# A change to a kernel

A Trainium2 kernel in raw Bass. Each change is traced through the code before it is run; then its result is given, and at the end why.

## The inputs

From the reference program:

~~~python
kernel_name = 'mk_flamingo_gated_d1_seqx_r4_4fb9d1'
~~~

The reference program's inputs, by name, type and shape:

~~~text
x: float32 [4, 1024, 256]
ctx_1024: float32 [4, 154, 256]
mask_BxS2_bk0: bool [4, 154]
g_xattn: float32 [1]
g_ffn: float32 [1]
L0_xattn_W_Q: float32 [256, 256]
L0_xattn_b_Q: float32 [256]
L0_xattn_W_K: float32 [256, 256]
L0_xattn_b_K: float32 [256]
L0_xattn_W_V: float32 [256, 256]
L0_xattn_b_V: float32 [256]
L0_xattn_W_O: float32 [256, 256]
L0_xattn_b_O: float32 [256]
L0_ffn_w_gate: int32 [768, 256]
L0_ffn_w_up: int32 [768, 256]
L0_ffn_w_down: int32 [256, 768]
~~~

## The kernel

This version passes the check below. Parts that the changes do not touch are left out, as marked.

~~~python
from contextlib import ExitStack
import concourse.bass as bass
from concourse import mybir
ALU = mybir.AluOpType
ACT = mybir.ActivationFunctionType
AX = mybir.AxisListType
F32 = mybir.dt.float32
F16 = mybir.dt.float16
I32 = mybir.dt.int32
U8 = mybir.dt.uint8
P = 128
EPS = 1e-5
WEIGHT_SCALE = 1.0 / 127.0
BATCH, SEQ, DIM = 4, 1024, 256
# ... lines 15 to 17 left out
HIDDEN = 768
CHUNK = 512
TILES = CHUNK // P
CHUNKS = BATCH * SEQ // CHUNK
PER_BATCH = SEQ // CHUNK
DT = DIM // P
HT = HIDDEN // P
# ... lines 25 to 39 left out
EXP_SCALE = 1.0 / (QK_SCALE * QK_SCALE * DH ** 0.5)
NARROW_MAX = 127.0
X_SCALE = 1024.0
# ... lines 43 to 46 left out
def flamingo_block(nc, x, ctx_t, mask, g_xattn, g_ffn, w_q, b_q, w_k, b_k, w_v, b_v, w_o, b_o,
# ... lines 48 to 50 left out
    with ExitStack() as ctx:
        def sb(name, shape, dtype=F32, stack=ctx):
            return stack.enter_context(nc.sbuf_tensor(name, shape, dtype))
        def sem(name, stack=ctx):
            return stack.enter_context(nc.semaphore(name))
        x_sb = sb("x_sb", [P, CHUNKS * TILES, DIM])
        ident = sb("ident", [P, P])
        ffn_gate = sb("ffn_gate", [P, 1])
        wi_gu = sb("wi_gu", [P, DT, 2, HIDDEN], I32)
        wi_d = sb("wi_d", [P, HT, DIM], I32)
        stats = sb("stats", [P, TILES, 6])
        mean_var = sb("mean_var", [P, TILES, 2])
        var_eps = sb("var_eps", [P, TILES])
        minus_half = sb("minus_half", [P, TILES])
        eps = sb("eps", [P, TILES])
# ... lines 66 to 71 stand in the diff
        narrow_flag = sb("narrow_flag", [1, 1], I32)
# ... lines 73 to 85 stand in the diff
                             mean_var, var_eps, eps, minus_half, rstd, xh, xh_t)
def first(n):
    return isinstance(n, int) and n == 0
def inverse_deviation(pool, n, stats_done, pool_step, var_eps, mean_var, eps, minus_half, rstd):
    pool.wait_ge(stats_done, n + 1)
    pool.tensor_tensor(var_eps[:], mean_var[:, :, 1], eps[:], ALU.add).then_inc(pool_step, 1)
    pool.wait_ge(pool_step, 2 * n + 1)
    pool.tensor_tensor(rstd[:], var_eps[:], minus_half[:], ALU.pow).then_inc(pool_step, 1)
def row_stats(dve, n, x_sb, stats, mean_var, stats_step, stats_done, normed, waiter):
    if not first(n):
        dve.wait_ge(normed, n)
    for t in range(TILES):
        last = dve.bn_stats(stats[:, t, :], x_sb[:, (TILES * n + t) % (TILES * CHUNKS), :])
    last.then_inc(stats_step, 1)
    dve.wait_ge(stats_step, n + 1)
    dve.tensor_copy(waiter[:], stats[:, 0, 0:1])
    for t in range(TILES):
        last = dve.bn_aggr(mean_var[:, t, :], stats[:, t, :])
    last.then_inc(stats_done, 1)
def normalise_rows(dve, n, x_sb, xh, mean_var, rstd, pool_step, xt_psum, normed):
    dve.wait_ge(pool_step, 2 * n + 2)
    if not first(n):
        dve.wait_ge(xt_psum, DT * n)
    for t in range(TILES):
        last = dve.tensor_scalar(xh[:, t, :], x_sb[:, TILES * n + t, :], mean_var[:, t, 0:1],
# ... lines 111 to 117 stand in the diff
    def a_sem(name):
        return sem(name, st)
    wq = a_sb("wq", [P, DT, DIM])
# ... lines 121 to 130 left out
    ctx2 = a_sb("ctx2", [P, DT, BATCH, 2, KEYS])
    mask_u8 = a_sb("mask_u8", [P, BATCH, KEYS], U8)
# ... lines 133 to 153 left out
    w_wide = a_sb("w_wide", [P, 2])
    ones_col = a_sb("ones_col", [P, 1])
    w_count = a_sb("w_count", [1, 1])
# ... lines 157 to 164 left out
    mx_bank = [bank(f"mx_bank{i}") for i in range(3)]
    st_bank = [bank(f"st_bank{i}") for i in range(2)]
# ... lines 167 to 204 left out
    xt_psum = a_sem("xt_psum")
    xt_sb = a_sem("xt_sb")
# ... lines 207 to 215 left out
    mxt_sb = a_sem("mxt_sb")
    max_stacked = a_sem("max_stacked")
    w_converted = a_sem("w_converted")
# ... lines 219 to 224 stand in the diff
    pv_psum = a_sem("pv_psum")
    pv_sb = a_sem("pv_sb")
    nt_psum = a_sem("nt_psum")
    rec_done = a_sem("rec_done")
    att_done = a_sem("att_done")
    at_psum = a_sem("at_psum")
# ... lines 231 to 240 stand in the diff
    def all_chunks(engine, chunk):
        with engine.Fori(0, BATCH - 1) as b:
            for j in range(PER_BATCH):
                chunk(b * PER_BATCH + j, b, j)
        for j in range(PER_BATCH):
            chunk((BATCH - 1) * PER_BATCH + j, BATCH - 1, j)
# ... lines 247 to 250 left out
    def peeled(b):
        return isinstance(b, int)
    with nc.Block() as block:
        @block.sync
        def _(sp):
# ... lines 256 to 259 left out
            sp.dma_start(wk[:], rows(w_k)).then_inc(k_params, 16)
            for t in range(DT):
                sp.dma_start(ctx2[:, t, :, 0, :], keys_t[:, t]).then_inc(k_params, 16)
            sp.dma_start(bk[:], b_k).then_inc(k_params, 16)
            sp.dma_start(wq[:], rows(w_q)).then_inc(q_params, 16)
            sp.dma_start(bq[:], b_q).then_inc(q_params, 16)
            sp.dma_start(x_sb[:, TILES:2 * TILES, :], x_rows[:, TILES:2 * TILES, :]).then_inc(x_second, 16)
            def bounce_q(n, parity, i, t):
                part, done, bounced = ((q_hi, q_hi_done, q_hi_bounced), (q_lo, q_lo_done, q_lo_bounced))[i]
                sp.wait_ge(done, DT * n + t + 1)
                sp.dma_start(q_scratch[parity, i, P * t:P * t + P, :], part[:, t, :]).then_inc(bounced[t], 16)
            def stack_half(n, parity, t):
                for block_row, i, bounced in ((0, 0, q_hi_bounced), (32, 0, q_hi_bounced), (64, 1, q_lo_bounced)):
                    sp.wait_ge(bounced[t], 16 * n + 16)
                    sp.dma_start(q_stack[block_row:block_row + 32, parity, HALF_PAIRS * t:HALF_PAIRS * (t + 1), :],
                                 q_scratch[parity, i, P * t:P * t + P, :].rearrange("(a d) n -> d a n", d=32)
                                 ).then_inc(q_stacked[t], 16)
            def stack_q(n, parity):
                bounce_q(n, parity, 0, 0)
                bounce_q(n, parity, 1, 0)
                bounce_q(n, parity, 0, 1)
                stack_half(n, parity, 0)
                bounce_q(n, parity, 1, 1)
                stack_half(n, parity, 1)
# ... lines 284 to 308 left out
            sp.dma_start(wv[:], rows(w_v)).then_inc(v_params, 16)
# ... lines 310 to 315 left out
            stack_half(0, 0, 0)
            bounce_q(0, 0, 0, 1)
            bounce_q(0, 0, 1, 1)
            for block_row, i in ((0, 0), (32, 1), (64, 0)):
                stack_k(1, block_row, i)
            stack_half(0, 0, 1)
            sp.dma_start(wo[:], rows(w_o)).then_inc(o_params, 16)
            sp.dma_start(bv[:], b_v).then_inc(o_params, 16)
            for g, gate in enumerate((g_xattn, g_ffn)):
                sp.dma_start(gates[:, g:g + 1], wide(gate).broadcast_to([P, 1])).then_inc(gate_params, 16)
            sp.dma_start(bo[:], wide(b_o).broadcast_to([P, DIM])).then_inc(gate_params, 16)
            sp.dma_start(x_sb[:, 2 * TILES:3 * TILES, :], x_rows[:, 2 * TILES:3 * TILES, :]).then_inc(x_third, 16)
            sp.wait_ge(v_step, 4)
            sp.wait_ge(v_fixed, 4)
            sp.wait_ge(zeroed, 2)
# ... lines 331 to 338 stand in the diff
            sp.dma_start(wi_d[:], rows(w_down_t)).then_inc(weights_loaded, 16)
            def chunk(c, b, j):
                moves_v = j == PER_BATCH - 1 and not peeled(b)
# ... lines 342 to 344 left out
                if not (peeled(b) and j == PER_BATCH - 1):
# ... lines 346 to 348 left out
                if not peeled(b):
                    stack_q(c + 2, j)
            all_chunks(sp, chunk)
        @block.gpsimd
        def _(pool):
            pool.dma_start(mask_u8[:], mask.unsqueeze(0).broadcast_to([P, BATCH, KEYS])).then_inc(mask_loaded, 16)
            pool.memset(ident[:], 0.0).then_inc(pool_init, 1)
            pool.memset(minus_half[:], -0.5).then_inc(pool_init, 1)
            pool.memset(eps[:], EPS).then_inc(pool_init, 1)
# ... lines 358 to 369 left out
            for r in range(2):
                pool.dma_start(k_stack[MAX_ROW + r:MAX_ROW + r + 1, :, :, :, r * KEYS:r * KEYS + KEYS]
                               .rearrange("q t b a k -> q (t b a) k"),
                               unit_row[0:1, :].unsqueeze(1).broadcast_to([1, BATCH * PAIRS, KEYS])).then_inc(fixed_rows, 16)
            pool.dma_start(q_stack[MASK_ROW:MASK_ROW + 1, :, :, :].rearrange("q s a n -> q (s a) n"),
                           mask_ones[0:1, :].unsqueeze(1).broadcast_to([1, 2 * PAIRS, CHUNK])).then_inc(fixed_rows, 16)
# ... lines 376 to 386 left out
            def normalise_x(n):
                pool.wait_ge({1: x_second, 2: x_third}.get(n, x_rest) if isinstance(n, int) else x_rest, 16)
                pool.wait_ge(pool_step, 2 * n + 2)
                pool.wait_ge(xt_psum, DT * n)
                rows_n = x_sb[:, bass.ds(TILES * (0 if isinstance(n, int) and n == CHUNKS else n), TILES), :]
                pool.tensor_tensor(xh[:], rows_n,
                                   mean_var[:, :, 0:1].broadcast_to([P, TILES, DIM]), ALU.subtract).then_inc(centred, 1)
                pool.wait_ge(centred, n)
                pool.tensor_tensor(xh[:], xh[:], rstd[:].unsqueeze(2).broadcast_to([P, TILES, DIM]),
                                   ALU.mult).then_inc(normed, 1)
# ... lines 397 to 427 left out
            pool.wait_ge(weights_loaded, 48)
            pool.tensor_copy(w_gu16[:], wi_gu[:]).then_inc(w_converted, 1)
            pool.tensor_copy(w_d16[:], wi_d[:]).then_inc(w_converted, 1)
            with pool.Fori(0, CHUNKS - 3) as c:
                prepare(c + 3)
            inverse_deviation(pool, CHUNKS, stats_done, pool_step, var_eps, mean_var, eps, minus_half, rstd)
            normalise_x(CHUNKS)
        @block.scalar
        def _(act):
            act.sem_inc(exp_done, CREDIT["exp_done"])
            act.sem_inc(pv_sb, CREDIT["pv_sb"])
# ... lines 439 to 441 left out
            act.wait_ge(params_ready, 2)
            def xt_copy(n, t):
# ... lines 444 to 450 stand in the diff
                    act.wait_ge(q_hi_bounced[t], 16 * n)
                act.activation(q_hi[:, t, :], work[t][:, :], ACT.Identity, bias=bq[:, t:t + 1]).then_inc(q_hi_done, 1)
            def exp_tile(c, i):
# ... lines 454 to 457 left out
                act.activation(probs[0:n, i % (2 * ST_PER_GROUP), :], st_bank[i % 2][0:n, :], ACT.Exp,
                               scale=EXP_SCALE).then_inc(exp_done, 1)
            def pv_copy(c, g):
                act.wait_ge(pv_psum, GROUPS * c + (g + 1 + CREDIT["pv_psum"]))
                act.wait_ge(nt_psum, GROUPS * c + (g - 1 + CREDIT["nt_psum"]))
                act.copy(ou[:, g % 2, :], pv_bank[:, :]).then_inc(pv_sb, 1)
            def at_copy(c, t):
                act.wait_ge(at_psum, DT * c + (t + 1 + CREDIT["at_psum"]))
                act.wait_ge(o_psum, 2 * c + CREDIT["o_psum"])
                act.copy(att_t[:, t, :], (work[1], mx_bank[2])[t][:, :]).then_inc(at_sb, 1)
            def prepare_q(n):
                for t in range(DT):
                    xt_copy(n, t)
                for t in range(DT):
                    q_copy(n, t)
            def v_copies(b):
                for part, (tile, r) in enumerate(PV_PARTS):
# ... lines 475 to 477 left out
                    act.activation(v_all[0:m, b, :, part, 0, :], heads, ACT.Copy,
                                   scale=head_rows[0:m, r:r + 1] if tile == 1 else 1.0).then_inc(v_step, 1)
            def mask_rows_of(t):
                act.wait_ge(mask_step, 4)
                act.wait_ge(k_zeroed, 1)
                for b in range(BATCH):
                    last = act.copy(k_stack[MASK_ROW:MASK_ROW + 1, t, b, :, :].rearrange("q a (r k) -> q (a r) k", r=2),
# ... lines 485 to 487 left out
            prepare_q(0)
            mask_rows_of(1)
            act.wait_ge(pool_init, 7)
# ... lines 491 to 501 stand in the diff
            act.activation(att_gate[:], gates[:, 0:1], ACT.Tanh).then_inc(gates_tanh, 1)
            act.activation(ffn_gate[:], gates[:, 1:2], ACT.Tanh).then_inc(gates_tanh, 1)
            for t in range(DT):
                last = act.copy(bv_wide[:, t, :], bv[:, t:t + 1].broadcast_to([P, P]))
            last.then_inc(bv_ready, 1)
            act.wait_ge(gates_tanh, 2)
            act.activation(wo[:], wo[:], ACT.Copy, scale=att_gate[:, 0:1]).then_inc(wo_ready, 1)
# ... lines 509 to 511 left out
            def chunk(c, b, j):
# ... lines 513 to 517 left out
                last_chunk = peeled(b) and j == PER_BATCH - 1
                if not peeled(b):
                    for t in range(DT):
# ... lines 521 to 526 stand in the diff
                    exp_tile(c + 1, 0)
                    exp_tile(c + 1, 1)
                if not peeled(b):
                    q_copy(c + 2, 1)
                if not last_chunk:
                    exp_tile(c + 1, 2)
                    exp_tile(c + 1, 3)
                at_copy(c, 1)
                if not last_chunk:
                    exp_tile(c + 1, 4)
                    exp_tile(c + 1, 5)
            all_chunks(act, chunk)
        @block.vector
        def _(dve):
            dve.sem_inc(mx_reduced, CREDIT["mx_reduced"])
            dve.sem_inc(x1_done, CREDIT["x1_done"])
            def chunk_stats(n):
                row_stats(dve, n, x_sb, stats, mean_var, stats_step, stats_done, normed, waiter)
            def chunk_norm(n):
                normalise_rows(dve, n, x_sb, xh, mean_var, rstd, pool_step, xt_psum, normed)
            dve.wait_ge(x_first, 16)
            chunk_stats(0)
# ... lines 549 to 551 left out
            dve.tensor_reduce(some_valid[:], mask_f[:], AX.X, ALU.min).then_inc(mask_step, 1)
            dve.wait_ge(mask_step, 2)
            dve.tensor_scalar(some_valid[:], some_valid[:], -QK_SCALE, QK_SCALE, ALU.mult, ALU.add).then_inc(mask_step, 1)
# ... lines 555 to 560 left out
            def split_k(t):
# ... lines 562 to 572 left out
                dve.tensor_tensor(k_lo[:, t], k_f[:, t], k_hi[:, t], ALU.subtract).then_inc(k_split, 1)
            def q_low(n, t):
# ... lines 575 to 577 left out
                dve.scalar_tensor_tensor(q_lo[:, t, :], work[t][:, :], bq[:, t:t + 1], q_hi[:, t, :],
                                         ALU.add, ALU.subtract).then_inc(q_lo_done, 1)
# ... lines 580 to 584 left out
            def max_tile(n, m):
# ... lines 586 to 588 left out
                dve.wait_ge(mx_psum, MX * n + m + 1)
                dve.tensor_reduce(neg_max[:, t, 2 * p:2 * p + 2],
                                  mx_bank[m % 3][:, 0:PAIR_KEYS].rearrange("q (r k) -> q r k", r=2),
                                  AX.X, ALU.max, negate=True).then_inc(mx_reduced, 1)
            def max_copy(n):
# ... lines 594 to 596 left out
                dve.tensor_scalar(neg_max_t[:, :], mx_bank[0][0:HEADS, :], 1.0 / MAX_UNIT, None,
                                  ALU.mult).then_inc(mxt_sb, 1)
            def normalise(c, g):
# ... lines 600 to 605 left out
                dve.tensor_tensor(dst, src[:, :, :, 0, :], rec[:, g % 2].unsqueeze(3).broadcast_to([P, TILES, 4, DH]),
                                  ALU.mult).then_inc(att_done, 1)
# ... lines 608 to 613 left out
            for m in range(MX):
                max_tile(0, m)
                if m in Q1_LOW_AT:
                    q_low(1, Q1_LOW_AT.index(m))
# ... lines 618 to 620 left out
            dve.scalar_tensor_tensor(bo[:], bo[:], att_gate[:, 0:1], pv_bank[:, 0:DIM], ALU.mult,
                                     ALU.add).then_inc(bo_ready, 1)
            dve.wait_ge(x_third, 16)
            chunk_stats(2)
            def chunk(c, b, j):
                last_chunk = peeled(b) and j == PER_BATCH - 1
                if last_chunk:
                    dve.wait_ge(weights_loaded, 48)
                    dve.tensor_reduce(w_top[:, 0:1], wi_gu[:].rearrange("p t w n -> p (t w n)"), AX.X,
                                      ALU.max, apply_absolute_value=True)
                    dve.tensor_reduce(w_top[:, 1:2], wi_d[:].rearrange("p t n -> p (t n)"), AX.X,
# ... lines 632 to 641 stand in the diff
                            max_tile(c + 1, m)
                    if g >= 2:
                        normalise(c, g - 2)
                if not last_chunk:
                    max_copy(c + 1)
                normalise(c, 2)
                if not peeled(b):
                    dve.wait_ge(x_rest, 16)
# ... lines 650 to 656 stand in the diff
        @block.tensor
        def _(pe):
            pe.sem_inc(pv_psum, CREDIT["pv_psum"])
            pe.sem_inc(nt_psum, CREDIT["nt_psum"])
            pe.sem_inc(at_psum, CREDIT["at_psum"])
            pe.sem_inc(o_psum, CREDIT["o_psum"])
            def x_transposes(n, t):
# ... lines 664 to 670 stand in the diff
                for k in range(DT):
                    last = pe.matmul(work[t][:, :], wq[:, k, P * t:P * t + P], xh_t[:, k, :],
                                     start=(k == 0), stop=(k == DT - 1))
                last.then_inc(q_psum, 1)
            def max_scores(n, b, parity, m):
                t, p = max_place(m)
                if m % (MX // DT) == 0:
                    pe.wait_ge(q_stacked[m // (MX // DT)], 16 * STACK_DMAS * (n + 1))
                    if m == 0 and not first(n):
                        pe.wait_ge(mxt_sb, n)
                before = m - 3 if m >= 3 else (MX - 2, MX - 1, MX - 3)[m] - MX
                pe.wait_ge(mx_reduced, MX * n + (before + 1 + CREDIT["mx_reduced"]))
                pe.matmul(mx_bank[m % 3][:, 0:PAIR_KEYS], q_stack[0:MAX_ROW, parity, p, P * t:P * t + P],
                          k_stack[0:MAX_ROW, p // HALF_PAIRS, b, p % HALF_PAIRS, :], start=True, stop=True).then_inc(mx_psum, 1)
            def max_transposes(n):
                pe.wait_ge(mx_reduced, MX * n + (MX + CREDIT["mx_reduced"]))
# ... lines 687 to 689 left out
            def scores(c, b, parity, i):
                if i == 0:
                    pe.wait_ge(max_stacked, 16 * 2 * (c + 1))
                tile, p = i % 3, i // 3
                m = TILE_ROWS[tile]
                pe.wait_ge(exp_done, ST_PER_CHUNK * c + (i - 1 + CREDIT["exp_done"]))
                pe.matmul(st_bank[i % 2][0:m, :], k_stack[:, p // HALF_PAIRS, b, p % HALF_PAIRS, ROWS * tile:ROWS * tile + m],
                          q_stack[:, parity, p, :], start=True, stop=True).then_inc(st_psum, 1)
# ... lines 698 to 713 left out
            def norm_transposes(c, g):
                pe.wait_ge(pv_sb, GROUPS * c + (g + 1 + CREDIT["pv_sb"]))
                for i in range(TILES):
                    last = pe.transpose(nt_bank[g][:, P * i:P * i + P], ou[:, g % 2, P * i:P * i + P], ident[:])
                last.then_inc(nt_psum, 1)
            def att_transposes(c, t):
                pe.wait_ge(att_done, GROUPS * c + 2 * t + 2)
                for i in range(TILES):
                    last = pe.transpose((work[1], mx_bank[2])[t][:, P * i:P * i + P], att[:, i, P * t:P * t + P], ident[:])
                last.then_inc(at_psum, 1)
            def out_project(c, u, k):
                if k:
                    pe.wait_ge(at_sb, DT * c + DT)
                for i in range(2):
                    q0 = P * (2 * u + i)
                    last = pe.matmul(work[u][:, DIM * i:DIM * i + DIM], att_t[:, k, q0:q0 + P], wo[:, k, :],
# ... lines 730 to 737 stand in the diff
                    keys = ctx2[:, :, b, :, :].rearrange("p t r k -> p t (r k)")
                    for k in range(DT):
                        last = pe.matmul(v_banks[tile][0:m, 0:DIM], keys[:, k, ROWS * tile:ROWS * tile + m], wv[:, k, :],
                                         start=(k == 0), stop=(k == DT - 1))
                    last.then_inc(v_psum, 1)
            def k_project(t):
                for half in range(2):
                    if t:
                        pe.wait_ge(k_step, half + 1)
                    for k in range(DT):
                        last = pe.matmul(st_bank[half][:, 0:PAIR_KEYS], wk[:, k, P * t:P * t + P],
                                         ctx2[:, k, 2 * half:2 * half + 2, 0, :], start=(k == 0), stop=(k == DT - 1))
                    last.then_inc(k_psum, 1)
            def first_maxes(m0, m1):
                for m in range(m0, m1):
                    if m % (MX // DT) == 0:
                        pe.wait_ge(k_stacked[m // (MX // DT)], 16 * K_STACK_DMAS)
                        pe.wait_ge(mask_rows, m // (MX // DT) + 1)
                    max_scores(0, 0, 0, m)
# ... lines 757 to 759 left out
            for t in range(DT):
                x_transposes(0, t)
# ... lines 762 to 767 left out
            v_project(0)
            v_project(1)
            pe.wait_ge(fixed_rows, 16 * FIXED_ROW_DMAS)
            first_maxes(0, 9)
# ... lines 772 to 787 stand in the diff
            for k in range(DT):
                last = pe.matmul(pv_bank[:, 0:DIM], bv_wide[:, k, :], wo[:, k, :], start=(k == 0), stop=(k == DT - 1))
            last.then_inc(bo_psum, 1)
            max_transposes(0)
            for i in range(ST_PER_GROUP):
                scores(0, 0, 0, i)
            pe.wait_ge(mxt_sb, 1)
            pe.wait_ge(bo_ready, 1)
            pe.wait_ge(zeroed, 3)
            def chunk(c, b, j):
# ... lines 798 to 807 stand in the diff
                    def maxes(count):
                        for _ in range(count):
                            if order and not last_chunk:
                                max_scores(n, nb, nj, order.pop(0))
                    for s in range(2):
                        scores(c, b, j, i + 2 * s)
                        maxes(1)
                        scores(c, b, j, i + 2 * s + 1)
# ... lines 816 to 818 left out
                    scores(c, b, j, i + 4)
                    maxes(1)
                    scores(c, b, j, i + 5)
# ... lines 822 to 825 left out
                    maxes(MX)
                values(c, b, GROUPS - 1, 0)
                if not last_chunk:
# ... lines 829 to 831 left out
                if not peeled(b):
                    for t in range(DT):
                        x_transposes(c + 2, t)
                att_transposes(c, 0)
                values(c, b, GROUPS - 1, 1)
# ... lines 837 to 850 stand in the diff
                    pe.wait_ge(q_lo_done, DT * (c + 2) + 1)
# ... lines 852 to 862 stand in the diff
                    scores(n, nb, nj, 5)
                out_project(c, 1, 1)
            all_chunks(pe, chunk)
def feed_forward(nc, st, sb, sem, out_rows, x_sb, ident, ffn_gate, wi_gu, wi_d, stats, mean_var,
                 var_eps, eps, minus_half, rstd, xh, xh_t):
    def f_sb(name, shape, dtype=F32):
        return sb(name, shape, dtype, st)
    def f_sem(name):
        return sem(name, st)
    w_gu = f_sb("w_gu", [P, DT, 2, HIDDEN])
    w_d = f_sb("w_d", [P, HT, DIM])
    waiter = f_sb("f_waiter", [P, 1])
    silu = f_sb("silu", [P, 2, CHUNK])
    hidden = f_sb("hidden", [P, 2, HT, CHUNK])
# ... lines 877 to 879 left out
    xt_bank = [bank(f"xt_bank{i}") for i in range(2)]
# ... lines 881 to 888 left out
    xt_psum = f_sem("f_xt_psum")
    xt_sb = f_sem("f_xt_sb")
# ... lines 891 to 904 left out
    with nc.Block() as block:
        @block.sync
        def _(sp):
# ... lines 908 to 912 left out
            sp.wait_ge(stored, 16 * CHUNKS)
        @block.gpsimd
        def _(pool):
            pool.sem_inc(pool_step, 2)
            with pool.Fori(0, CHUNKS - 1) as c:
                inverse_deviation(pool, c + 1, stats_done, pool_step, var_eps, mean_var, eps, minus_half, rstd)
# ... lines 919 to 928 stand in the diff
                    act.wait_ge(gate_psum, HT * c + h + 1)
                    if not (first(c) and h < 2):
                        act.wait_ge(hidden_done, HT * c + h - 1)
# ... lines 932 to 934 left out
        def _(dve):
            dve.sem_inc(y_done, Y_CREDIT)
            for done in (stats_step, stats_done, normed):
                dve.sem_inc(done, 1)
            dve.tensor_scalar(w_d[:], wi_d[:], WEIGHT_SCALE, None, ALU.mult).then_inc(w_ready, 1)
            def chunk_stats(n):
                row_stats(dve, n, x_sb, stats, mean_var, stats_step, stats_done, normed, waiter)
            def chunk_norm(n):
                normalise_rows(dve, n, x_sb, xh, mean_var, rstd, pool_step, xt_psum, normed)
            def residual(c, u):
                dve.wait_ge(down_psum, 2 * c + u + 1)
                rows = x_sb[:, bass.ds(TILES * c + 2 * u, 2), :]
                dve.scalar_tensor_tensor(rows, down_bank[u][:, :].rearrange("q (t d) -> q t d", t=2),
                                         ffn_gate[:, 0:1], rows, ALU.mult, ALU.add).then_inc(y_done, 1)
            def chunk(c, parity):
                last_chunk = isinstance(c, int) and c == CHUNKS - 1
# ... lines 951 to 953 left out
                for h in range(HT):
                    dve.wait_ge(up_psum, HT * c + h + 1)
                    dve.wait_ge(silu_done, HT * c + h + 1)
                    dve.tensor_tensor(hidden[:, parity, h, :], up_bank[h % 2][:, :], silu[:, h % 2, :],
                                      ALU.mult).then_inc(hidden_done, 1)
# ... lines 959 to 966 left out
        def _(pe):
            pe.wait_ge(w_ready, 2)
            def x_transposes(n):
                if not first(n):
                    pe.wait_ge(normed, n + 1)
                for t in range(DT):
                    if not first(n):
                        pe.wait_ge(xt_sb, DT * n)
                    for i in range(TILES):
                        last = pe.transpose(xt_bank[t][:, P * i:P * i + P], xh[:, i, P * t:P * t + P], ident[:])
                    last.then_inc(xt_psum, 1)
            def gate_up(c, h):
                if not (first(c) and h < 2):
                    pe.wait_ge(hidden_done, HT * c + h - 1)
                for which, (banks, done) in enumerate(((gate_bank, gate_psum), (up_bank, up_psum))):
                    for k in range(DT):
                        last = pe.matmul(banks[h % 2][:, :], w_gu[:, k, which, P * h:P * h + P], xh_t[:, k, :],
                                         start=(k == 0), stop=(k == DT - 1))
                    last.then_inc(done, 1)
            def down(c, parity, u):
                pe.wait_ge(hidden_done, HT * c + HT)
                pe.wait_ge(y_done, 2 * c + (u - 1 + Y_CREDIT))
                for i in range(2):
                    q0 = P * (2 * u + i)
                    for h in range(HT):
# ... lines 992 to 998 stand in the diff
                    gate_up(c, h)
                    if h == 1 and not first(c):
                        for u in range(2):
                            down(c - 1, 1 - parity, u)
                if isinstance(c, int) and c == CHUNKS - 1:
                    for u in range(2):
                        down(c, parity, u)
                else:
# ... lines 1007 to 1020 stand in the diff
    h_lo = f_sb("h_lo", [P, 2, HT, CHUNK], F16)
    out_gate = f_sb("out_gate", [P, 1])
    def bank(name):
        return st.enter_context(nc.psum_tensor("n_" + name, [P, 512], F32))
    xt_bank = [bank(f"xt_bank{i}") for i in range(2)]
# ... lines 1026 to 1033 left out
    xt_psum = f_sem("xt_psum")
    xt_hi_done = f_sem("xt_hi_done")
    xt_lo_done = f_sem("xt_lo_done")
# ... lines 1037 to 1041 left out
    h_lo_done = f_sem("h_lo_done")
# ... lines 1043 to 1046 left out
    def loop(engine, chunk):
# ... lines 1048 to 1051 left out
        chunk(CHUNKS - 1, (CHUNKS - 1) % 2)
    with nc.Block() as block:
        @block.sync
        def _(sp):
# ... lines 1056 to 1060 left out
            sp.wait_ge(stored, 16 * CHUNKS)
        @block.gpsimd
        def _(pool):
            pool.sem_inc(pool_step, 2)
            with pool.Fori(0, CHUNKS - 1) as c:
# ... lines 1066 to 1071 stand in the diff
                    act.wait_ge(xt_psum, DT * n + t + 1)
                    if not (isinstance(n, int) and n < 2) and t == 0:
                        act.wait_ge(up_psum, HT * (n - 1))
                    act.activation(xt_hi[:, parity, t, :], xt_bank[t][:, :], ACT.Copy, scale=X_SCALE).then_inc(xt_hi_done, 1)
            def high(c, parity, h):
                act.wait_ge(hidden_done, HT * c + h + 1)
# ... lines 1078 to 1084 stand in the diff
                    if not (first(c) and h < 2):
                        act.wait_ge(hidden_done, HT * c + h - 1)
                    act.activation(silu[:, h % 2, :], gate_bank[h % 2][:, :], ACT.Silu,
                                   scale=WEIGHT_SCALE / X_SCALE).then_inc(silu_done, 1)
                    if h >= 1:
                        high(c, parity, h - 1)
                    if h == 2 and not (isinstance(c, int) and c == CHUNKS - 1):
                        x_high(c + 1, 1 - parity)
                high(c, parity, HT - 1)
            loop(act, chunk)
        @block.vector
        def _(dve):
# ... lines 1097 to 1102 stand in the diff
                normalise_rows(dve, n, x_sb, xh, mean_var, rstd, pool_step, xt_psum, normed)
            def x_low(n, parity):
                for t in range(DT):
                    dve.wait_ge(xt_hi_done, DT * n + t + 1)
                    dve.scalar_tensor_tensor(xt_lo[:, parity, t, :], xt_bank[t][:, :], X_SCALE, xt_hi[:, parity, t, :],
                                             ALU.mult, ALU.subtract).then_inc(xt_lo_done, 1)
            def low(c, parity, h):
                dve.wait_ge(h_hi_done, HT * c + h + 1)
                dve.tensor_tensor(h_lo[:, parity, h, :], hidden[:, h % 2, :], h_hi[:, parity, h, :],
                                  ALU.subtract).then_inc(h_lo_done, 1)
            def residual(c, u):
                dve.wait_ge(down_psum, 2 * c + u + 1)
# ... lines 1115 to 1122 stand in the diff
                    dve.wait_ge(up_psum, HT * c + h + 1)
                    dve.wait_ge(silu_done, HT * c + h + 1)
                    if not (first(c) and h < 2):
                        dve.wait_ge(h_lo_done, HT * c + h - 1)
# ... lines 1127 to 1133 stand in the diff
                    if h == 1 and not last_chunk:
                        chunk_norm(c + 1)
                    if h in (3, 4) and not first(c):
                        residual(c - 1, h - 3)
                    if h == 2 and not last_chunk:
                        x_low(c + 1, 1 - parity)
                low(c, parity, HT - 1)
                if last_chunk:
# ... lines 1142 to 1145 left out
        def _(pe):
            def x_transposes(n):
                if not first(n):
                    pe.wait_ge(normed, n + 1)
                for t in range(DT):
                    if not first(n):
                        pe.wait_ge(xt_lo_done, DT * n)
                    for i in range(TILES):
                        last = pe.transpose(xt_bank[t][:, P * i:P * i + P], xh[:, i, P * t:P * t + P], ident[:])
                    last.then_inc(xt_psum, 1)
            def gate_up(c, parity, h):
                if not (first(c) and h < 2):
                    pe.wait_ge(hidden_done, HT * c + h - 1)
                for which, (banks, done) in enumerate(((gate_bank, gate_psum), (up_bank, up_psum))):
                    for part in (xt_hi, xt_lo):
                        for k in range(DT):
                            last = pe.matmul(banks[h % 2][:, :], w_gu[:, k, which, P * h:P * h + P], part[:, parity, k, :],
# ... lines 1163 to 1179 stand in the diff
                pe.wait_ge(xt_lo_done, DT * c + DT)
                for h in range(HT):
                    gate_up(c, parity, h)
                    if h == 2 and not last_chunk:
                        x_transposes(c + 1)
                    if h in (1, 2) and not first(c):
                        down(c - 1, 1 - parity, h - 1)
                if last_chunk:
# ... lines 1188 to 1221 left out
~~~

## The check

Each version is built for the chip and then run in the instruction-level simulator with its race detector on. The run must end, and the outputs must be finite and agree with the reference within bounds. A version can fail by a data race, a semaphore race, a deadlock, NaN or inf, wrong values, a read of memory that it has not written, or a refusal by the build. The simulator fills memory that was never written with NaN and refuses most reads of bytes that still belong to an earlier tile.

## Change 1, to the kernel above

~~~diff
--- before.py
+++ after.py
@@ -66,6 +66,8 @@
         rstd = sb("rstd", [P, TILES])
         xh = sb("xh", [P, TILES, DIM])
         xh_t = sb("xh_t", [P, DT, CHUNK])
+        xt_hi = sb("xt_hi", [P, 2, DT, CHUNK], F16)
+        xt_lo = sb("xt_lo", [P, 2, DT, CHUNK], F16)
         weights_loaded = sem("weights_loaded")
         w_gu16 = sb("w_gu16", [P, DT, 2, HIDDEN], F16)
         w_d16 = sb("w_d16", [P, HT, DIM], F16)
@@ -73,13 +75,13 @@
         with ExitStack() as att_stack:
             attention(nc, att_stack, sb, sem, x_rows, x_sb, ident, ffn_gate, wi_gu, wi_d, stats,
                       mean_var, var_eps, eps, minus_half, rstd, xh, xh_t, weights_loaded,
-                      w_gu16, w_d16, narrow_flag, ctx_t, mask, g_xattn, g_ffn, w_q, b_q, w_k, b_k, w_v, b_v, w_o, b_o,
+                      w_gu16, w_d16, narrow_flag, xt_hi, xt_lo, ctx_t, mask, g_xattn, g_ffn, w_q, b_q, w_k, b_k, w_v, b_v, w_o, b_o,
                       w_gate_t, w_up_t, w_down_t)
         narrow = nc.values_load(narrow_flag[0:1, 0:1], min_val=0, max_val=1)
         with nc.If(narrow != 0):
             with ExitStack() as ffn_stack:
                 feed_forward_narrow(nc, ffn_stack, sb, sem, out_rows, x_sb, ident, ffn_gate, w_gu16, w_d16,
-                                    stats, mean_var, var_eps, eps, minus_half, rstd, xh)
+                                    stats, mean_var, var_eps, eps, minus_half, rstd, xh, xt_hi, xt_lo)
         with nc.Else():
             with ExitStack() as ffn_stack:
                 feed_forward(nc, ffn_stack, sb, sem, out_rows, x_sb, ident, ffn_gate, wi_gu, wi_d, stats,
@@ -111,7 +113,8 @@
                                  rstd[:, t:t + 1], ALU.subtract, ALU.mult)
     last.then_inc(normed, 1)
 def attention(nc, st, sb, sem, x_rows, x_sb, ident, ffn_gate, wi_gu, wi_d, stats, mean_var, var_eps,
-              eps, minus_half, rstd, xh, xh_t, weights_loaded, w_gu16, w_d16, narrow_flag, ctx_t, mask, g_xattn, g_ffn,
+              eps, minus_half, rstd, xh, xh_t, weights_loaded, w_gu16, w_d16, narrow_flag,
+              xt_hi, xt_lo, ctx_t, mask, g_xattn, g_ffn,
               w_q, b_q, w_k, b_k, w_v, b_v, w_o, b_o, w_gate_t, w_up_t, w_down_t):
     def a_sb(name, shape, dtype=F32):
         return sb(name, shape, dtype, st)
@@ -219,6 +222,8 @@
     wide_found = a_sem("wide_found")
     wide_counted = a_sem("wide_counted")
     narrow_set = a_sem("narrow_set")
+    next_hi_done = a_sem("next_hi_done")
+    next_lo_done = a_sem("next_lo_done")
     st_psum = a_sem("st_psum")
     exp_done = a_sem("exp_done")
     v_ready = [a_sem(f"v_ready{g}") for g in range(GROUPS)]
@@ -231,10 +236,12 @@
     at_sb = a_sem("at_sb")
     o_psum = a_sem("o_psum")
     x1_done = a_sem("x1_done")
+    xt_bank = mx_bank[1:]
+    next_bank = st_bank
     nt_bank = [work[0], work[1], work[0], mx_bank[1]]
     v_banks = [st_bank[0], st_bank[1], pv_bank]
     MX = TILES * PAIRS
-    Q1_LOW_AT = (25, 29)
+    Q1_LOW_AT = (14, 18)
     MX_STEPS = [0, 10, 21, MX]
     CREDIT = {"mx_reduced": 3, "exp_done": 2, "pv_psum": 2, "pv_sb": 2, "nt_psum": 2, "at_psum": DT,
               "o_psum": 2, "x1_done": 2}
@@ -331,8 +338,13 @@
             for g in range(GROUPS):
                 sp.dma_start(v_cur[0:ROWS, 2 * g:2 * g + 2, :, :, :],
                              v_all[0:ROWS, 0, 2 * g:2 * g + 2, :, :, :]).then_inc(v_ready[g], 16)
-            stack_q(1, 1)
+            bounce_q(1, 1, 0, 0)
+            bounce_q(1, 1, 1, 0)
+            bounce_q(1, 1, 0, 1)
+            stack_half(1, 1, 0)
+            bounce_q(1, 1, 1, 1)
             stack_max(0, 0)
+            stack_half(1, 1, 1)
             sp.dma_start(x_sb[:, 3 * TILES:, :], x_rows[:, 3 * TILES:, :]).then_inc(x_rest, 16)
             sp.dma_start(wi_gu[:, :, 0, :], rows(w_gate_t)).then_inc(weights_loaded, 16)
             sp.dma_start(wi_gu[:, :, 1, :], rows(w_up_t)).then_inc(weights_loaded, 16)
@@ -444,7 +456,7 @@
                 act.wait_ge(xt_psum, DT * n + t + 1)
                 if not first(n):
                     act.wait_ge(q_psum, DT * n)
-                act.copy(xh_t[:, t, :], mx_bank[1 + t][:, :]).then_inc(xt_sb, 1)
+                act.copy(xh_t[:, t, :], xt_bank[t][:, :]).then_inc(xt_sb, 1)
             def q_copy(n, t):
                 act.wait_ge(q_psum, DT * n + t + 1)
                 if not first(n):
@@ -491,11 +503,8 @@
             act.wait_ge(v_fixed, 1)
             v_copies(0)
             v_copies(1)
-            for t in range(DT):
-                xt_copy(1, t)
+            prepare_q(1)
             v_copies(2)
-            for t in range(DT):
-                q_copy(1, t)
             v_copies(3)
             act.wait_ge(gate_params, 48)
             act.wait_ge(o_params, 32)
@@ -521,6 +530,11 @@
                         xt_copy(c + 2, t)
                 at_copy(c, 0)
                 pv_copy(c, GROUPS - 1)
+                if last_chunk:
+                    for t in range(DT):
+                        act.wait_ge(xt_psum, DT * CHUNKS + t + 1)
+                        act.copy(xh_t[:, t, :], next_bank[t][:, :])
+                        act.activation(xt_hi[:, 0, t, :], next_bank[t][:, :], ACT.Copy, scale=X_SCALE).then_inc(next_hi_done, 1)
                 if not peeled(b):
                     q_copy(c + 2, 0)
                 if not last_chunk:
@@ -632,10 +646,6 @@
                                       ALU.max, apply_absolute_value=True).then_inc(wide_found, 1)
                     dve.wait_ge(wide_found, 1)
                     dve.tensor_scalar(w_wide[:], w_top[:], NARROW_MAX, None, ALU.is_gt).then_inc(wide_found, 1)
-                    dve.wait_ge(wide_counted, 1)
-                    dve.tensor_reduce(w_count[:], mx_bank[0][0:1, 0:2], AX.X, ALU.max).then_inc(narrow_set, 1)
-                    dve.wait_ge(narrow_set, 1)
-                    dve.tensor_scalar(narrow_flag[:], w_count[:], 0.0, None, ALU.is_equal).then_inc(narrow_set, 1)
                 for g in range(1, GROUPS):
                     if not last_chunk:
                         for m in range(MX_STEPS[g - 1], MX_STEPS[g]):
@@ -650,7 +660,17 @@
                     chunk_stats(c + 3)
                     for t in range(DT):
                         q_low(c + 2, t)
+                if last_chunk:
+                    dve.wait_ge(wide_counted, 1)
+                    dve.tensor_reduce(w_count[:], mx_bank[0][0:1, 0:2], AX.X, ALU.max).then_inc(narrow_set, 1)
+                    dve.wait_ge(narrow_set, 1)
+                    dve.tensor_scalar(narrow_flag[:], w_count[:], 0.0, None, ALU.is_equal).then_inc(narrow_set, 1)
                 normalise(c, 3)
+                if last_chunk:
+                    for t in range(DT):
+                        dve.wait_ge(next_hi_done, t + 1)
+                        dve.scalar_tensor_tensor(xt_lo[:, 0, t, :], next_bank[t][:, :], X_SCALE, xt_hi[:, 0, t, :],
+                                                 ALU.mult, ALU.subtract).then_inc(next_lo_done, 1)
                 for u in range(2):
                     residual(c, u)
             all_chunks(dve, chunk)
@@ -664,7 +684,7 @@
                 if t == 0:
                     pe.wait_ge(normed, n + 1)
                 for i in range(TILES):
-                    last = pe.transpose(mx_bank[1 + t][:, P * i:P * i + P], xh[:, i, P * t:P * t + P], ident[:])
+                    last = pe.transpose((next_bank if isinstance(n, int) and n == CHUNKS else xt_bank)[t][:, P * i:P * i + P], xh[:, i, P * t:P * t + P], ident[:])
                 last.then_inc(xt_psum, 1)
             def q_project(n, t):
                 pe.wait_ge(xt_sb, DT * n + DT)
@@ -730,8 +750,8 @@
                                      start=(k == 0 and i == 0), stop=bool(k), skip_group_check=True)
                 if k:
                     last.then_inc(o_psum, 1)
-            def v_project(b):
-                for tile in range(3):
+            def v_project(b, tiles=range(3)):
+                for tile in tiles:
                     m = TILE_ROWS[tile]
                     if b:
                         pe.wait_ge(v_step, 4 * (b - 1) + (1, 3, 4)[tile])
@@ -772,16 +792,18 @@
             pe.wait_ge(mx_reduced, 9 + CREDIT["mx_reduced"])
             for t in range(DT):
                 x_transposes(1, t)
-            v_project(2)
             pe.wait_ge(xt_sb, 2 * DT)
             pe.wait_ge(q_lo_done, DT)
-            first_maxes(9, 16)
+            first_maxes(9, 12)
             q_project(1, 0)
-            first_maxes(16, 22)
+            first_maxes(12, 16)
             q_project(1, 1)
-            first_maxes(22, 27)
-            v_project(3)
-            first_maxes(27, MX)
+            first_maxes(16, 19)
+            for b in range(2, BATCH):
+                for tile in range(3):
+                    v_project(b, [tile])
+                    first_maxes(19 + 2 * (3 * (b - 2) + tile), 21 + 2 * (3 * (b - 2) + tile))
+            first_maxes(31, MX)
             pe.wait_ge(v_step, 4 * BATCH)
             pe.wait_ge(bv_ready, 1)
             pe.wait_ge(wo_ready, 1)
@@ -798,10 +820,6 @@
                 n, nb, nj = c + 1, (b if j == 0 else b + 1), 1 - j
                 last_chunk = peeled(b) and j == PER_BATCH - 1
                 for g in range(1, GROUPS):
-                    if last_chunk and g == 2:
-                        pe.wait_ge(wide_found, 2)
-                        pe.matmul(mx_bank[0][0:1, 0:2], ones_col[:], w_wide[:], start=True,
-                                  stop=True).then_inc(wide_counted, 1)
                     i = ST_PER_GROUP * g
                     m0, m1 = MX_STEPS[g - 1], MX_STEPS[g]
                     order = list(range(m0, m1))
@@ -837,14 +855,20 @@
                 if not peeled(b):
                     pe.wait_ge(att_done, GROUPS * c + 3)
                     q_project(c + 2, 0)
-                if not last_chunk:
+                if not peeled(b):
                     scores(n, nb, nj, 0)
                     scores(n, nb, nj, 1)
                 pe.wait_ge(at_sb, DT * c + 1)
                 if not peeled(b):
                     q_project(c + 2, 1)
+                if last_chunk:
+                    pe.wait_ge(wide_found, 2)
+                    pe.matmul(mx_bank[0][0:1, 0:2], ones_col[:], w_wide[:], start=True,
+                              stop=True).then_inc(wide_counted, 1)
+                    for t in range(DT):
+                        x_transposes(CHUNKS, t)
                 norm_transposes(c, 3)
-                if not last_chunk:
+                if not peeled(b):
                     scores(n, nb, nj, 2)
                     scores(n, nb, nj, 3)
                 if not peeled(b):
@@ -852,11 +876,17 @@
                 else:
                     pe.wait_ge(att_done, GROUPS * c + 3)
                 out_project(c, 0, 0)
+                if peeled(b) and not last_chunk:
+                    scores(n, nb, nj, 0)
+                    scores(n, nb, nj, 1)
                 att_transposes(c, 1)
                 if not peeled(b):
                     pe.wait_ge(q_lo_done, DT * (c + 2) + 2)
                 out_project(c, 1, 0)
                 if not last_chunk:
+                    if peeled(b):
+                        scores(n, nb, nj, 2)
+                        scores(n, nb, nj, 3)
                     scores(n, nb, nj, 4)
                 out_project(c, 0, 1)
                 if not last_chunk:
@@ -919,10 +949,13 @@
         @block.scalar
         def _(act):
             act.activation(w_gu[:], wi_gu[:], ACT.Copy, scale=WEIGHT_SCALE).then_inc(w_ready, 1)
+            act.sem_inc(xt_sb, DT)
             def chunk(c, parity):
                 for t in range(DT):
+                    if first(c):
+                        break
                     act.wait_ge(xt_psum, DT * c + t + 1)
-                    if not first(c) and t == 0:
+                    if t == 0:
                         act.wait_ge(up_psum, HT * c)
                     act.copy(xh_t[:, t, :], xt_bank[t][:, :]).then_inc(xt_sb, 1)
                 for h in range(HT):
@@ -992,7 +1025,7 @@
                         last = pe.matmul(down_bank[u][:, DIM * i:DIM * i + DIM], hidden[:, parity, h, q0:q0 + P],
                                          w_d[:, h, :], start=(h == 0), stop=(h == HT - 1))
                 last.then_inc(down_psum, 1)
-            x_transposes(0)
+            pe.sem_inc(xt_psum, DT)
             def chunk(c, parity):
                 pe.wait_ge(xt_sb, DT * c + DT)
                 for h in range(HT):
@@ -1007,14 +1040,12 @@
                     x_transposes(c + 1)
             loop(pe, chunk)
 def feed_forward_narrow(nc, st, sb, sem, out_rows, x_sb, ident, ffn_gate, w_gu, w_d, stats, mean_var,
-                        var_eps, eps, minus_half, rstd, xh):
+                        var_eps, eps, minus_half, rstd, xh, xt_hi, xt_lo):
     def f_sb(name, shape, dtype=F32):
         return sb("n_" + name, shape, dtype, st)
     def f_sem(name):
         return sem("n_" + name, st)
     waiter = f_sb("waiter", [P, 1])
-    xt_hi = f_sb("xt_hi", [P, 2, DT, CHUNK], F16)
-    xt_lo = f_sb("xt_lo", [P, 2, DT, CHUNK], F16)
     silu = f_sb("silu", [P, 2, CHUNK])
     hidden = f_sb("hidden", [P, 2, CHUNK])
     h_hi = f_sb("h_hi", [P, 2, HT, CHUNK], F16)
@@ -1066,6 +1097,7 @@
                 inverse_deviation(pool, c + 1, stats_done, pool_step, var_eps, mean_var, eps, minus_half, rstd)
         @block.scalar
         def _(act):
+            act.sem_inc(xt_hi_done, DT)
             act.mul(out_gate[:], ffn_gate[:], WEIGHT_SCALE / HIDDEN_SCALE).then_inc(gate_ready, 1)
             def x_high(n, parity):
                 for t in range(DT):
@@ -1078,7 +1110,6 @@
                 if h == 0 and not (isinstance(c, int) and c < 2):
                     act.wait_ge(down_psum, 2 * (c - 1))
                 act.copy(h_hi[:, parity, h, :], hidden[:, h % 2, :]).then_inc(h_hi_done, 1)
-            x_high(0, 0)
             def chunk(c, parity):
                 for h in range(HT):
                     act.wait_ge(gate_psum, HT * c + h + 1)
@@ -1097,6 +1128,7 @@
             dve.sem_inc(y_done, Y_CREDIT)
             for done in (stats_step, stats_done, normed):
                 dve.sem_inc(done, 1)
+            dve.sem_inc(xt_lo_done, DT)
             def chunk_stats(n):
                 row_stats(dve, n, x_sb, stats, mean_var, stats_step, stats_done, normed, waiter)
             def chunk_norm(n):
@@ -1115,8 +1147,8 @@
                 rows = x_sb[:, bass.ds(TILES * c + 2 * u, 2), :]
                 dve.scalar_tensor_tensor(rows, down_bank[u][:, :].rearrange("q (t d) -> q t d", t=2),
                                          out_gate[:, 0:1], rows, ALU.mult, ALU.add).then_inc(y_done, 1)
-            x_low(0, 0)
             dve.wait_ge(gate_ready, 1)
+            chunk_stats(1)
             def chunk(c, parity):
                 last_chunk = isinstance(c, int) and c == CHUNKS - 1
                 for h in range(HT):
@@ -1127,7 +1159,7 @@
                     dve.scalar_tensor_tensor(hidden[:, h % 2, :], up_bank[h % 2][:, :],
                                              HIDDEN_SCALE * WEIGHT_SCALE / X_SCALE, silu[:, h % 2, :],
                                              ALU.mult, ALU.mult).then_inc(hidden_done, 1)
-                    if h == 0 and not last_chunk:
+                    if h == 0 and not last_chunk and not first(c):
                         chunk_stats(c + 1)
                     if h >= 1:
                         low(c, parity, h - 1)
@@ -1163,17 +1195,18 @@
                                              start=(part is xt_hi and k == 0), stop=(part is xt_lo and k == DT - 1))
                     last.then_inc(done, 1)
             def down(c, parity, u):
-                pe.wait_ge(h_lo_done, HT * c + HT)
                 pe.wait_ge(y_done, 2 * c + (u - 1 + Y_CREDIT))
                 for i in range(2):
                     q0 = P * (2 * u + i)
                     for h in range(HT):
+                        if u == 0 and i == 0 and h in (0, HT - 1):
+                            pe.wait_ge(h_lo_done, HT * c + (HT if h else HT - 1))
                         for part in (h_hi, h_lo):
                             last = pe.matmul(down_bank[u][:, DIM * i:DIM * i + DIM], part[:, parity, h, q0:q0 + P],
                                              w_d[:, h, :], start=(h == 0 and part is h_hi),
                                              stop=(h == HT - 1 and part is h_lo))
                 last.then_inc(down_psum, 1)
-            x_transposes(0)
+            pe.sem_inc(xt_psum, DT)
             def chunk(c, parity):
                 last_chunk = isinstance(c, int) and c == CHUNKS - 1
                 pe.wait_ge(xt_hi_done, DT * c + DT)
~~~

### Trace

1. Hunks in order.
- Outer scope: `xt_hi`, `xt_lo` [P,2,DT,CHUNK] F16 move here from the narrow function and are passed down.
- Attention: new `next_hi_done`, `next_lo_done`; `xt_bank = mx_bank[1:]`, `next_bank = st_bank`; `Q1_LOW_AT` (14,18).
- SP: `stack_q(1,1)` is unrolled with `stack_max(0,0)` before its last half.
- ACT: `prepare_q(1)` before `v_copies(2)`; the last chunk copies `next_bank` to `xh_t` and `xt_hi`.
- DVE: the flag computation moves late; `xt_lo` is made in the last chunk.
- PE: `x_transposes` picks its bank; `v_project` is per tile and interleaved; the wide matmul moves; scores of the peeled non-last chunk move; `x_transposes(CHUNKS, t)` is added.
- Wide feed-forward: chunk 0 transposes and copies become `sem_inc`.
- Narrow: the same, plus early `chunk_stats(1)` and a split wait in `down`.

2. Space. Each buffer is 2·2·512·2 = 4096 B, so 8 KiB now also lives during attention and the wide path. Attention's `k_stack`, `q_stack` and `probs` allocations are left out, so no total can be formed. It stays an open risk.

3. SP order. `bounce_q(1,1,1,1)` waits `q_lo_done` 4, from `q_low(1,1)` after m=18. `stack_max(0,0)` follows the maxima of chunk 0. Does PE need `stack_half(1,1,1)` before that? Its data is first needed at `max_scores(1,...)` with m=16, inside chunk 0, after `scores(0,...,0)` has waited `max_stacked`. No cycle arises.

4. Startup on PE. After m=8, `mx_reduced` 9+3 frees all mx banks. `x_transposes(1,t)` fills mx_bank[1] and [2], and `xt_sb` 4 waits for both copies before m=9. `q_project(1,0)` writes work[0] after `q_lo_done` 2, so chunk 0's readers are finished. It is issued before m=12. DVE reaches `q_low(1,0)` after m=14, and ACT's `q_copy(1,0)` needs only `q_psum` 3 and `q_hi_bounced[0]` 16. The latter comes from `bounce_q(0,...)`, ahead of these SP waits. `q_project(1,1)` is issued before m=16; DVE needs it after m=18. DVE can always reduce m=12 to let m=15 go. This closes by order.

5. V tiles. With `MX_STEPS` and nt widths (4·2·DH = 128 columns, DH=16), PAIRS = 8 and MX = 32. The calls cover 9–12, 12–16, 16–19, then pairs 19–21, 21–23, 23–25, 25–27, 27–29, 29–31, then 31–32. No m is skipped or repeated. For b=2 the waits are `v_step` 5, 7, 8, all from `v_copies(1)`, which precedes `prepare_q(1)`. For b=3 they are 9, 11, 12, from `v_copies(2)`, whose matmuls are already issued. ACT is past `q_copy(1,1)` because `q_project(1,1)` was issued earlier. `v_psum` order is unchanged.

6. Peeled chunk c=6. PE issues `out_project(6,0,0)`, scores 0, 1, `att_transposes`, `out_project(6,1,0)`, scores 2, 3, 4, then `out_project(6,0,1)`, which waits `at_sb` 14. ACT runs exp 0, 1, 2, 3 before `at_copy(6,1)`. Could ACT starve? Scores 2 and 3 are issued before the `at_sb` 14 wait, and score 4 waits for exp 2, whose score is out. Score 5 waits for exp 3. There is no cycle. The bank guard inside `scores` moves with it.

7. Last chunk c=7, wide matmul. `wide_found` reaches 2 early on DVE. mx_bank[0]'s prior reader is `max_copy(7)`; `scores(7,...,0)` waits `max_stacked`, which follows it. DVE waits `wide_counted` 1 after `normalise(7,2)`; PE reaches the matmul after `at_sb` 15, which needs only normalise 0 and 1. `narrow_set` still separates the reduction from the flag write.

8. Are st_bank[0] and [1] still being read by exp when `x_transposes(8,t)` writes them? PE has waited `at_sb` DT·7+1 = 15, which is `at_copy(7,0)`. On ACT the printed tail shows only chunk c+1 exps after that copy, so exps 22 and 23 precede it, and ScalarE is strict FIFO. No later scores exist in this chunk. Closed by `pe.wait_ge(at_sb, DT * c + 1)`.

9. `normed` 9: DVE gives 1, Pool gives 8 for n=1..8. `normalise_x(8)` needs `xt_psum` 16, reached by chunks 0..7, and statistics 9, from `chunk_stats(8)` at c=5. That reads tile (32+t)%32, the updated chunk 0. Pool needs nothing from c=7, so PE proceeds and `xt_psum` becomes 18.

10. ACT waits 17 and 18. `at_copy(7,0)` and `pv_copy(7,3)` are already past, so `norm_transposes(7,3)` is not starved. Overwriting `xh_t` is safe: `q_copy(7,t)` waited for both projections of chunk 7. DVE reads st_bank[t] only after `next_hi_done` t+1, while ACT may be on the other bank. No same-bank overlap appears. The operands are one PSUM and one SBUF input with an SBUF F16 output, legal for VectorE. `next_lo_done` has no waiter; its data is consumed in the next Block.

11. Wide path. `xt_sb` = 2 and `xt_psum` = 2 replace chunk 0's events. PE waits `xt_sb` 2, `chunk_norm(1)` waits `xt_psum` 2, and ACT for c=1 waits 3 and 4. Each increment comes from the engine that makes the later ones. `xh_t` holds chunk 0.

12. Narrow path. `xt_hi_done`, `xt_lo_done` and `xt_psum` start at 2, and PE's chunk 0 waits match with data at parity 0. `chunk_stats(1)` waits `normed` 1 (credit), gives `stats_done` 2, and Pool gives `pool_step` 4. The in-loop call is skipped for c=0 and produces n=2 at c=1, so no count is doubled.

13. `down`: at u=0, i=0, h=0 it waits HT·c+5, covering h=0..4; at h=5 it waits HT·c+6. Later i and u follow those waits. Each `h_lo` increment follows its `h_hi` by `h_hi_done`. For the final chunk, `low(c, parity, HT - 1)` supplies 6.

14. Forecast: no fault is found. The riskiest new access is the transpose of chunk 8 into `st_bank`, closed by the `at_sb` 15 wait. The residue is the unseen SBUF total, so the version should pass.

Verdict before the run: it passes the check (chance of passing: 84 in 100).

### Result

The version passed the check.

## Why change 1 passed

A near version failed with a data race:

~~~text
PsumBankConflict: PSUM bank conflict (core 0): Activation READ(st_bank0) and the earlier DVE READ(st_bank0) both use PSUM bank 5, partitions 0-31, and nothing orders them: the earlier instruction is DVE instruction #469 and engine Activation is only synchronized with DVE instructions through #468.
[cut]
~~~

From that version to this one:

~~~diff
--- before.py
+++ after.py
@@ -223,5 +223,4 @@
     wide_counted = a_sem("wide_counted")
     narrow_set = a_sem("narrow_set")
-    next_sb = a_sem("next_sb")
     next_hi_done = a_sem("next_hi_done")
     next_lo_done = a_sem("next_lo_done")
@@ -535,4 +534,5 @@
                     for t in range(DT):
                         act.wait_ge(xt_psum, DT * CHUNKS + t + 1)
+                        act.copy(xh_t[:, t, :], next_bank[t][:, :])
                         act.activation(xt_hi[:, 0, t, :], next_bank[t][:, :], ACT.Copy, scale=X_SCALE).then_inc(next_hi_done, 1)
                 if not peeled(b):
@@ -547,7 +547,4 @@
                     exp_tile(c + 1, 3)
                 at_copy(c, 1)
-                if last_chunk:
-                    for t in range(DT):
-                        act.copy(xh_t[:, t, :], next_bank[t][:, :]).then_inc(next_sb, 1)
                 if not last_chunk:
                     exp_tile(c + 1, 4)
@@ -1203,6 +1200,6 @@
                     q0 = P * (2 * u + i)
                     for h in range(HT):
-                        if (u, i) == (0, 0) and h >= HT - 2:
-                            pe.wait_ge(h_lo_done, HT * c + h + 1)
+                        if u == 0 and i == 0 and h in (0, HT - 1):
+                            pe.wait_ge(h_lo_done, HT * c + (HT if h else HT - 1))
                         for part in (h_hi, h_lo):
                             last = pe.matmul(down_bank[u][:, DIM * i:DIM * i + DIM], part[:, parity, h, q0:q0 + P],
~~~

The fragile place is the last chunk, where ACT and DVE both read `st_bank`. In this version ACT issues `act.copy(xh_t[:, t, :], next_bank[t][:, :])` and then the `xt_hi` activation, which carries `.then_inc(next_hi_done, 1)`. DVE reads the same bank only after `dve.wait_ge(next_hi_done, t + 1)`. ScalarE is strict FIFO, so both ACT reads of bank t stand before the increment that releases DVE.

In the near version the copies stood after `at_copy(c, 1)`. That copy's chain reaches back through `att_transposes(c, 1)` and its `att_done` wait to `normalise(c, 3)`, likely DVE #468. The DVE read for `xt_lo` comes next, likely #469. ACT had no wait on it: `next_lo_done` has no waiter in the printed lines. This fits "only synchronized with DVE instructions through #468". The message names `st_bank0`, bank 5, partitions 0-31, and two reads.

The deciding rule is on the PSUM skill page and in the message: two engines on one bank and quadrant must be ordered, even when both only read. The `h_lo_done` hunk waits in `down` on SBUF data and has no part in this conflict. The simulator pass says nothing about a chip; that is not run.

The trace in hindsight. The forecast was right. Step 10 decided it: DVE reads `st_bank[t]` only after `next_hi_done` t+1, while ACT can already be on the other bank. It did not spell out that the plain copy also precedes the increment, which is exactly what the near version lacked. Step 14 ranked the transpose into `st_bank` as riskiest instead. Step 2 left the SBUF total open, and the successful build settles it. Steps 6 and 8 leaned on `exp_tile` and ACT `chunk` lines that are partly left out (`scores` itself is printed), and step 5 inferred `PAIRS` = 8 from shapes.

To carry over. When a PSUM read is moved or added beside another engine's read of the same bank and quadrant, check that the two are ordered, for example that it carries or precedes the increment, attached to a compute instruction of its engine, that releases the other engine, or that it waits on that engine's read. Two reads of one bank and quadrant conflict as well.
